# A change to a kernel

A Trainium2 kernel in raw Bass. Each change is traced through the code before it is run; then its result is given, and at the end why.

## The inputs

From the reference program:

~~~python
kernel_name = 'mk_hybrid_d1_jaxref_r8_847b2b'
~~~

The reference program's inputs, by name, type and shape:

~~~text
L0_attn_a_x: float32 [1, 1024, 256]
L0_attn_a_qkv_w: float32 [768, 256]
L0_attn_a_qkv_norm_w: float32 [256]
L0_attn_a_proj_w: float32 [256, 256]
L0_attn_a_proj_norm_w: float32 [256]
L0_attn_a_norm_w: float32 [256]
L0_attn_a_s: float32 [16]
L0_attn_b_wq: float32 [256, 256]
L0_attn_b_wk: float32 [256, 256]
L0_attn_b_wv: float32 [256, 256]
L0_attn_b_wo: float32 [256, 256]
L0_attn_b_fq1_w: float32 [16, 16]
L0_attn_b_fq1_b: float32 [16]
L0_attn_b_fq2_w: float32 [16, 16]
L0_attn_b_fq2_b: float32 [16]
L0_attn_b_fk1_w: float32 [16, 16]
L0_attn_b_fk1_b: float32 [16]
L0_attn_b_fk2_w: float32 [16, 16]
L0_attn_b_fk2_b: float32 [16]
L0_attn_b_norm_w: float32 [16]
L0_ffn_router_w: float32 [256, 8]
L0_ffn_router_b: float32 [8]
L0_ffn_expert_w: float32 [8, 256, 256]
L0_ffn_expert_b: float32 [8, 256]
L0_ffn_out_w: float32 [256, 256]
L0_ffn_out_b: float32 [256]
~~~

## The kernel

This version passes the check below. Parts that the changes do not touch are left out, as marked.

~~~python
from contextlib import ExitStack
import numpy as np
import concourse.bass as bass
from concourse import mybir
F32 = mybir.dt.float32
F32R = mybir.dt.float32r
U32 = mybir.dt.uint32
ALU = mybir.AluOpType
ACT = mybir.ActivationFunctionType
AX = mybir.AxisListType
P = 128
T = 1024
D = 256
KH = D // P
HEADS = 16
DH = D // HEADS
NT = T // P
E = 8
GROUPS = E * D // 512
# ... lines 20 to 25 left out
C_ID, C_ONE, C_CAUSAL, C_DIFF, C_BLOCK, C_TT, C_PAIR, C_IOTA, C_EVEN, C_ODD, C_SECOND, C_REV, C_END = (
    0, 128, 256, 384, 512, 640, 768, 896, 904, 905, 906, 907, 908)
S_DECAY, S_HNORM, S_ROUTER, S_S, S_END = 0, 2, 3, 19, 35
R_QKVN, R_NORM, R_PROJN, R_B1, R_B2, R_OUTB, R_RB, R_END = (
    0, 256, 512, 768, 1280, 1792, 2048, 2056)
def head_of(j, i):
    return 8 * (i // 2) + 2 * j + i % 2
def build(nc, x, cst, small, rows, wqkv, wproj, bdiag, wq, wk, wv, wo, wexp, bexp, wout, out):
    with ExitStack() as ctx:
        def sb(name, shape, dt=F32):
            return ctx.enter_context(nc.sbuf_tensor(name, shape, dt))
        def sem(name):
            return ctx.enter_context(nc.semaphore(name))
        def psum(name, shape):
            return ctx.enter_context(nc.psum_tensor(name, shape, F32))
        S = psum("S", [P, 4 * 512])
        TA = psum("TA", [P, 512])
        TF = psum("TF", [P, 512])
        EX = psum("EX", [P, 2, 512])
        xs = sb("xs", [P, NT, D])
        c = sb("c", [P, C_END])
        sm = sb("sm", [P, S_END])
        rw = sb("rw", [P, R_END])
        wqkv_f = sb("wqkv_f", [P, KH, 3 * D])
        wproj_f = sb("wproj_f", [P, KH, D])
# ... lines 51 to 56 stand in the diff
        wo_f = sb("wo_f", [P, KH, D])
        wo_s = sb("wo_s", [P, KH, D])
        wb_hi = sb("wb_hi", [P, KH, 5 * D], F32R)
# ... lines 60 to 64 left out
        we_hi = sb("we_hi", [P, KH, E * D], F32R)
        we_lo = sb("we_lo", [P, KH, E * D], F32R)
        be_f = sb("be_f", [2, E * D])
        be = sb("be", [P, E * D], F32R)
        pair = sb("pair", [P, P], F32R)
# ... lines 70 to 83 left out
        lam_p = sb("lam_p", [P, KH])
# ... lines 85 to 87 left out
        rs_a = sb("rs_a", [P, 1])
# ... lines 89 to 91 left out
        f1 = sb("f1", [P, 512])
        f2 = sb("f2", [P, 512])
        qk = sb("qk", [P, 512])
# ... lines 95 to 102 stand in the diff
        state_b = sb("state_b", [P, KH, P])
        sbd_a = sb("sbd_a", [P, KH, P])
        sbd_b = sb("sbd_b", [P, KH, P])
# ... lines 106 to 111 stand in the diff
        r2 = sb("r2", [P, HEADS])
        r2m = sb("r2m", [P, 1])
        z_hi = sb("z_hi", [P, D], F32R)
# ... lines 115 to 120 left out
        xn = sb("xn", [P, D])
        xr = sb("xr", [P, D])
        x_hi = sb("x_hi", [P, D], F32R)
        x_lo = sb("x_lo", [P, D], F32R)
# ... lines 125 to 135 left out
        tern_tmp = pr[:].rearrange("p s t -> p (s t)")[:, 0:KH * 3 * D]
# ... lines 137 to 140 left out
        ld_c, ld_sm, ld_rows, ld_x0, ld_x = sem("ld_c"), sem("ld_sm"), sem("ld_rows"), sem("ld_x0"), sem("ld_x")
        ld_norms = sem("ld_norms")
        ld_wqkv, ld_wproj, ld_b, ld_e, ld_be, ld_wout = (
            sem("ld_wqkv"), sem("ld_wproj"), sem("ld_b"), sem("ld_e"), sem("ld_be"), sem("ld_wout"))
        s_abs, s_sum, s_mean, s_scaled, s_lt, s_tern = (
            sem("s_abs"), sem("s_sum"), sem("s_mean"), sem("s_scaled"), sem("s_lt"), sem("s_tern"))
        s_neg, s_exp, s_decay, s_fill = sem("s_neg"), sem("s_exp"), sem("s_decay"), sem("s_fill")
        s_fold, s_bhi, s_blo, s_wos = sem("s_fold"), sem("s_bhi"), sem("s_blo"), sem("s_wos")
# ... lines 149 to 158 stand in the diff
        f_st, f_mv, f_u, f_rs, f_xn, f_xr, f_T, f_hi, f_lo, f_lg = (
            sem("f_st"), sem("f_mv"), sem("f_u"), sem("f_rs"), sem("f_xn"), sem("f_xr"), sem("f_T"), sem("f_hi"),
            sem("f_lo"), sem("f_lg"))
        f_g, f_d, f_th, f_ex, f_gelu, f_acc, f_aT, f_ahi, f_alo, f_y, f_x = (
# ... lines 163 to 173 stand in the diff
        def steps(eng, step, between):
            step(0, "a", "a", False, False)
            between()
            step(1, "a", "a", True, False)
            with eng.Fori(2, NT - 1) as n:
                step(n, "a", "a", True, True)
            step(NT - 1, "a", "b", True, True)
            with eng.Fori(NT, 2 * NT - 1) as n:
                step(n, "b", "b", True, True)
            step(2 * NT - 1, "b", None, True, True)
            step(2 * NT, None, None, True, True)
            step(2 * NT + 1, None, None, False, True)
        block = ctx.enter_context(nc.Block())
        @block.sync
        def _(sp):
# ... lines 189 to 206 left out
            sp.wait_ge(st_out, 16 * NT)
        @block.gpsimd
        def _(pool):
            pool.memset(mhalf[:], -0.5)
            pool.memset(state_a[:], 0.0)
            pool.memset(state_b[:], 0.0)
            pool.memset(sbd_a[:], 0.0)
            pool.memset(sbd_b[:], 0.0).then_inc(at_sbd, 1)
            pool.memset(be[:].bitcast(F32), 0.0).then_inc(s_fill, 1)
            pool.wait_ge(s_fill, 1)
            def start(kind, n):
                since(pool, at_v, n)
                since(pool, at_u, n + 1)
                if kind == "a":
                    pool.tensor_tensor(rs_a[:], var_a[:], mhalf[:, 0:1], ALU.pow).then_inc(s_pow, 1)
                    pool.wait_ge(s_pow, n + 1)
                    pool.tensor_tensor(rs_a[:], rs_a[:], wmean[:, 0:1], ALU.mult).then_inc(at_rs, 1)
# ... lines 224 to 230 stand in the diff
            def decayed_q(n):
                since(pool, at_qT, n + 1)
# ... lines 233 to 243 stand in the diff
                    pool.tensor_tensor(r2m[:], r2[:, 0:1], wmean[:, 1:2], ALU.mult).then_inc(at_r2, 1)
                else:
                    since(pool, at_u2, n + 1)
                    pool.tensor_tensor(r2[:], u2[:], mhalf[:], ALU.pow).then_inc(at_r2, 1)
            def own_heads(kind, n):
                since(pool, at_state, n + 1)
                state, sbd = (state_a, sbd_a) if kind == "a" else (state_b, sbd_b)
                pool.tensor_tensor(sbd[:], state[:], c[:, C_BLOCK:C_BLOCK + P].unsqueeze(1).to_broadcast([P, KH, P]),
                                   ALU.mult).then_inc(at_sbd, 1)
            def root_x(n):
                since(pool, f_u, n + 1)
                pool.tensor_tensor(rs_f[:], var_f[:], mhalf[:, 0:1], ALU.pow).then_inc(f_rs, 1)
            def biased_x(u):
# ... lines 257 to 266 stand in the diff
                if front == "a":
                    decayed_k(n + 1)
                if front == "b":
                    products(n + 1)
                if kind:
                    root_x(n)
                if front == "a":
                    decayed_q(n + 1)
            def between():
                pool.wait_ge(ld_rows, 16)
                pool.wait_ge(s_ehi, 1)
                pool.tensor_tensor(we_lo[:, 1, :], we_f[:, 1, :], we_hi[:, 1, :].bitcast(F32),
                                   ALU.subtract).then_inc(s_elo, 1)
            pool.wait_ge(ld_norms, 16)
# ... lines 281 to 286 stand in the diff
            pool.wait_ge(s_mean, 2)
            steps(pool, step, between)
        @block.scalar
        def _(act):
            act.wait_ge(ld_c, 16)
            act.wait_ge(s_neg, 2)
            for j in range(4):
                for i in range(4):
                    h = head_of(j, i)
                    act.activation(decay[:, 4 * j + i, :], c[:, C_DIFF:C_DIFF + P], ACT.Exp,
                                   scale=neg_s[:, h:h + 1])
            for k in range(KH):
                act.activation(lam_q[:, k, :], c[:, C_TT:C_TT + P], ACT.Exp, scale=neg_sf[:, k:k + 1])
            act.activation(lam_p[:], neg_sf[:], ACT.Exp, scale=float(P))
            act.activation(lam_k[:], neg_s[:], ACT.Exp, scale=c[:, C_REV:C_REV + 1]).then_inc(s_exp, 1)
            act.wait_ge(s_mean, 1)
            act.preload_act_table(ACT.Gelu_apprx_tanh)
            act.activation(tern_tmp, wqkv_f[:].rearrange("p k n -> p (k n)"), ACT.Copy,
                           scale=wscale[:, 0:1]).then_inc(s_scaled, 1)
            def second_ternary():
                act.wait_ge(s_mean, 2)
                act.activation(tern2, wproj_f[:].rearrange("p k n -> p (k n)"), ACT.Copy,
                               scale=wscale[:, 1:2]).then_inc(s_scaled, 1)
            def hi_h(n):
                since(act, at_hT, n + 1)
# ... lines 312 to 339 stand in the diff
                since(act, at_zT, n + 1)
                act.activation(z_hi[:], TA[:, 0:D], ACT.Copy).then_inc(at_zhi, 1)
            def tanh(u):
                since(act, f_d, u + 1)
                act.activation(th[:], dl[:], ACT.Tanh, scale=0.5).then_inc(f_th, 1)
            def gelu(u, g):
                since(act, f_acc, E * u - E + 2 * g + 2)
                since(act, f_ex, GROUPS * u + g + 1)
                act.activation(hb[:, g, :], EX[:, g % 2, :], ACT.Gelu_apprx_tanh).then_inc(f_gelu, 1)
            def hi_a(u):
                since(act, f_aT, u + 1)
# ... lines 351 to 378 stand in the diff
                act.wait_ge(ld_be, 16)
                act.wait_ge(s_fill, 1)
                act.activation(be[0:2, :], be_f[:], ACT.Copy).then_inc(s_be, 1)
                act.wait_ge(ld_wout, 16)
                act.activation(wout_hi[:], wout_f[:], ACT.Copy)
                act.wait_ge(ld_b, 16 * 5)
                act.activation(wb_hi[:, :, 4 * D:5 * D], wv_f[:], ACT.Copy)
                act.wait_ge(s_fold, 1)
                act.activation(wb_hi[:, :, 0:4 * D], S[:].rearrange("p (k n) -> p k n", k=KH), ACT.Copy)
                act.wait_ge(s_wos, 1)
                act.activation(wo_hi[:], wo_s[:], ACT.Copy).then_inc(s_bhi, 1)
            act.wait_ge(ld_wproj, 16)
# ... lines 391 to 397 stand in the diff
        @block.tensor
        def _(pe):
            pe.wait_ge(ld_c, 16)
            for m in range(2):
                pe.wait_ge(s_abs, m + 1)
                pe.matmul((TA, TF)[m][:, 0:1], c[:, C_ONE:C_ONE + P], absum[:, m:m + 1], start=True, stop=True).then_inc(s_sum, 1)
            def turn_h(n):
                since(pe, at_h, n + 1)
                for k in range(KH):
                    last = pe.transpose(S[:, P * k:P * k + P], hn[:, P * k:P * k + P], ident)
                last.then_inc(at_hT, 1)
            def project(kind, n):
                since(pe, at_hi, n + 1)
# ... lines 411 to 466 stand in the diff
            def project_out(kind, n):
                since(pe, at_zhi, n + 1)
                since(pe, at_zlo, n + 1)
                w_hi, w_lo = (wproj_t, None) if kind == "a" else (wo_hi, wo_lo)
                passes = [(z_hi, w_hi), (z_lo, w_hi)] + ([(z_hi, w_lo)] if w_lo is not None else [])
                for k in range(KH):
                    for i, (z, w) in enumerate(passes):
                        last = pe.matmul(TA[:, D:2 * D], z[:, P * k:P * k + P], w[:, k, :],
                                         start=(k == 0 and i == 0), stop=(k == KH - 1 and i == len(passes) - 1))
# ... lines 476 to 484 stand in the diff
                since(pe, f_lo, u + 1)
                for k in range(KH):
                    for i, (h, w) in enumerate(((x_hi, wr_hi), (x_hi, wr_lo), (x_lo, wr_hi))):
# ... lines 488 to 504 stand in the diff
            def mix_out(u):
                since(pe, f_ahi, u + 1)
# ... lines 507 to 553 stand in the diff
                        for f in range(KH):
                            last = pe.matmul(S[:, 1024 * k + D * m + P * f:1024 * k + D * m + P * f + P],
                                             w[:, f, P * k:P * k + P], bd[:, m, :], start=True, stop=True)
                last.then_inc(s_fold, 1)
# ... lines 558 to 562 left out
            turn_h(0)
            project("a", 0)
            turn_qk(0)
# ... lines 566 to 568 left out
        def _(dve):
# ... lines 570 to 590 left out
            def prep(kind, n):
                xt = tile_of(kind, n)
                dve.bn_stats(st_a[:], xt).then_inc(at_st, 1)
                since(dve, at_st, n + 1)
                dve.sem_inc(passed, 1)
                dve.bn_aggr(mv_a[:], st_a[:]).then_inc(at_mv, 1)
                since(dve, at_mv, n + 1)
                if kind == "a":
                    dve.tensor_scalar(var_a[:], mv_a[:, 1:2], 1.0 + EPS32, LN_EPS * EPS32, ALU.mult,
                                      ALU.add).then_inc(at_u, 1)
                    since(dve, at_hT, n)
                    dve.scalar_tensor_tensor(out=hn[:], in0=xt, scalar=mv_a[:, 0:1], in1=rw[:, R_QKVN:R_QKVN + D],
                                             op0=ALU.subtract, op1=ALU.mult).then_inc(at_h, 1)
                else:
                    dve.tensor_scalar(var_a[:], mv_a[:, 1:2], LN_EPS, None, ALU.add).then_inc(at_u, 1)
                    since(dve, at_hT, n)
                    dve.tensor_scalar(hn[:], xt, mv_a[:, 0:1], None, ALU.subtract).then_inc(at_h, 1)
            def lo_h(n):
                since(dve, at_hi, n + 1)
                dve.tensor_tensor(h_lo[:], S[:, 0:D], h_hi[:].bitcast(F32), ALU.subtract).then_inc(at_lo, 1)
            def features(n):
                since(dve, at_rs, n + 1)
                since(dve, at_proj, n + 1)
                dve.scalar_tensor_tensor(out=f1[:], in0=S[:, 0:512], scalar=rs_a[:, 0:1], in1=rw[:, R_B1:R_B1 + 512],
# ... lines 615 to 620 stand in the diff
                    m = (decay[:, 8 * half:8 * half + 8, :] if kind == "a" else
                         causal.unsqueeze(1).to_broadcast([P, 8, P]))
                    dve.tensor_tensor(pr[:, 8 * half:8 * half + 8, :],
# ... lines 624 to 638 stand in the diff
                    since(dve, at_u1, n + 1)
# ... lines 640 to 649 stand in the diff
                    since(dve, at_r2, n + 1)
# ... lines 651 to 656 stand in the diff
            def residual_a(kind, n):
                xt = tile_of(kind, n)
                since(dve, f_xr, n)
                since(dve, at_y, n + 1)
                if kind == "a":
                    since(dve, at_r2, n + 1)
                    dve.scalar_tensor_tensor(out=xc[:], in0=TA[:, D:2 * D], scalar=r2m[:, 0:1], in1=xt,
                                             op0=ALU.mult, op1=ALU.add).then_inc(at_x, 1)
                else:
                    dve.tensor_tensor(xc[:], TA[:, D:2 * D], xt, ALU.add).then_inc(at_x, 1)
            def stats_x(u):
# ... lines 668 to 670 left out
                dve.sem_inc(passed, 1)
                dve.bn_aggr(mv_f[:], st_f[:]).then_inc(f_mv, 1)
                since(dve, f_mv, u + 1)
                dve.tensor_scalar(var_f[:], mv_f[:, 1:2], LN_EPS, None, ALU.add).then_inc(f_u, 1)
            def norm_x(u):
                since(dve, f_T, u)
                since(dve, f_rs, u + 1)
# ... lines 678 to 685 stand in the diff
                since(dve, f_g, G_STEPS * u + 1)
                dve.sem_inc(passed, 1)
                dve.max(m8[:], lg[:]).then_inc(f_g, 1)
                since(dve, f_g, G_STEPS * u + 2)
                dve.tensor_tensor(dl[:], m8[:, 0:1], m8[:, 1:2], ALU.subtract).then_inc(f_d, 1)
                dve.max_index(ix[:], m8[:], lg[:]).then_inc(f_g, 1)
                since(dve, f_g, G_STEPS * u + 3)
                dve.tensor_copy(ixf[:], ix[:, 0:2]).then_inc(f_g, 1)
                since(dve, f_th, u + 1)
                dve.tensor_scalar(g12[:, 0:1], th[:], 0.5, 0.5, ALU.mult, ALU.add)
                dve.tensor_scalar(g12[:, 1:2], th[:], -0.5, 0.5, ALU.mult, ALU.add).then_inc(f_g, 1)
                since(dve, f_g, G_STEPS * u + 5)
                for i in range(2):
                    dve.tensor_scalar(oh[:, i, :], c[:, C_IOTA:C_IOTA + E], ixf[:, i:i + 1], g12[:, i:i + 1],
                                      ALU.is_equal, ALU.mult).then_inc(f_g, 1)
                since(dve, f_g, G_STEPS * u + 7)
                dve.tensor_tensor(gates[:], oh[:, 0, :], oh[:, 1, :], ALU.add).then_inc(f_g, 1)
                since(dve, f_g, G_STEPS * u + 8)
            def combine(u, g):
                since(dve, f_gelu, GROUPS * u + g + 1)
                for e in (2 * g, 2 * g + 1):
                    h = hb[:, g, D * (e % 2):D * (e % 2) + D]
                    if e == 0:
                        since(dve, f_aT, u)
                        dve.tensor_scalar(acc[:, 0, :], h, gates[:, 0:1], None, ALU.mult).then_inc(f_acc, 1)
                    else:
                        since(dve, f_acc, E * u + e)
                        dve.scalar_tensor_tensor(out=acc[:, e % 2, :], in0=h, scalar=gates[:, e:e + 1],
                                                 in1=acc[:, (e + 1) % 2, :], op0=ALU.mult, op1=ALU.add).then_inc(f_acc, 1)
            def lo_a(u):
                since(dve, f_ahi, u + 1)
                dve.tensor_tensor(a_lo[:], TF[:, 0:D], a_hi[:].bitcast(F32), ALU.subtract).then_inc(f_alo, 1)
            def residual_f(u):
# ... lines 719 to 756 stand in the diff
                if mix:
                    combine(n - 1, 2)
                if kind:
                    norm_x(n)
            def between():
                dve.wait_ge(s_ehi, 1)
                dve.tensor_tensor(we_lo[:, 0, :], we_f[:, 0, :], we_hi[:, 0, :].bitcast(F32),
                                  ALU.subtract).then_inc(s_elo, 1)
                dve.wait_ge(ld_b, 16 * 5)
                dve.tensor_scalar(wo_s[:], wo_f[:], sm[:, S_HNORM:S_HNORM + 1], None, ALU.mult).then_inc(s_wos, 1)
                dve.wait_ge(s_be, 1)
                dve.scalar_tensor_tensor(out=be[0:2, :], in0=be[0:2, :].bitcast(F32),
                                         scalar=c[0:2, C_SECOND:C_SECOND + 1], in1=be_f[:], op0=ALU.mult,
                                         op1=ALU.add).then_inc(s_be, 1)
# ... lines 771 to 774 left out
                dve.tensor_tensor(wb_lo[:, :, 4 * D:5 * D], wv_f[:], wb_hi[:, :, 4 * D:5 * D].bitcast(F32),
                                  ALU.subtract)
                dve.tensor_tensor(wb_lo[:, :, 0:4 * D], S[:].rearrange("p (k n) -> p k n", k=KH),
                                  wb_hi[:, :, 0:4 * D].bitcast(F32), ALU.subtract)
                dve.wait_ge(s_wos, 1)
                dve.tensor_tensor(wo_lo[:], wo_s[:], wo_hi[:].bitcast(F32), ALU.subtract).then_inc(s_blo, 1)
# ... lines 781 to 784 left out
            prep("a", 0)
            ternary(0, tern_tmp, KH * 3 * D, wqkv_t[:].rearrange("p k n -> p (k n)"))
# ... lines 787 to 796 stand in the diff
    return np.ascontiguousarray(a.reshape(KH, P, -1).transpose(1, 0, 2))
def constants():
# ... lines 799 to 804 left out
    a[:, C_BLOCK:C_BLOCK + P] = p // DH == t // DH
# ... lines 806 to 813 left out
def kernel(**inputs):
# ... lines 815 to 817 left out
    A, B, F = "L0_attn_a_", "L0_attn_b_", "L0_ffn_"
# ... lines 819 to 832 left out
    experts = a[F + "expert_w"].transpose(1, 0, 2).reshape(D, E * D)
# ... lines 834 to 847 left out
~~~

## The check

Each version is built for the chip and then run in the instruction-level simulator with its race detector on. The run must end, and the outputs must be finite and agree with the reference within bounds. A version can fail by a data race, a semaphore race, a deadlock, NaN or inf, wrong values, a read of memory that it has not written, or a refusal by the build. The simulator fills memory that was never written with NaN and refuses most reads of bytes that still belong to an earlier tile. The race detector takes semaphore waits and drains, with what follows from them, as order. Queue order serves between TensorE's matmuls and transposes, except in the row-tile case below; on another engine it does not order a compute instruction's write after an earlier compute instruction's read, whatever the distance. It also counts as data races, when nothing orders them, two engines on one PSUM bank and 32-partition quadrant, reads included; two matmuls from different row tiles of one tiling mode into one bank and quadrant; and two Pool instructions in which different Q7 cores both read or both write the same 16 partitions, the cores being counted from each operand's start partition. A wait on an engine's compute instruction covers its earlier compute instructions. Most reads of SBUF or PSUM bytes last written under another tensor's name are refused, padding included.

## Change 1, to the kernel above

~~~diff
--- before.py
+++ after.py
@@ -51,6 +51,7 @@
         wqkv_t = sb("wqkv_t", [P, KH, 3 * D], F32R)
         wproj_t = sb("wproj_t", [P, KH, D], F32R)
         bd = sb("bd", [P, 4, P])
+        norm2 = sb("norm2", [P, D])
         wq_n = sb("wq_n", [P, KH, D])
         wk_n = sb("wk_n", [P, KH, D])
         wv_f = sb("wv_f", [P, KH, D])
@@ -95,8 +96,8 @@
         v = sb("v", [P, D])
         qT = sb("qT", [P, KH, P])
         qTl = sb("qTl", [P, KH, P])
-        kTe = sb("kTe", [P, KH, P])
-        kTo = sb("kTo", [P, KH, P])
+        kT = sb("kT", [P, 2, KH, P])
+        o_sb = sb("o_sb", [P, D])
         kl = sb("kl", [P, D])
         pr = sb("pr", [P, SLOTS, P])
         state_a = sb("state_a", [P, KH, P])
@@ -106,6 +107,7 @@
         z1 = sb("z1", [P, D])
         z2 = sb("z2", [P, D])
         sq = sb("sq", [P, D])
+        sq2 = sb("sq2", [P, D])
         sums = sb("sums", [P, 2])
         u1 = sb("u1", [P, 1])
         u2 = sb("u2", [P, HEADS])
@@ -149,10 +151,10 @@
         s_ehi, s_elo, s_be = sem("s_ehi"), sem("s_elo"), sem("s_be")
         at_st, at_mv, at_u, at_rs, at_h, at_hT, at_hi, at_lo = (
             sem("at_st"), sem("at_mv"), sem("at_u"), sem("at_rs"), sem("at_h"), sem("at_hT"), sem("at_hi"), sem("at_lo"))
-        at_proj, at_f, at_qk, at_v, at_qkT, at_qT, at_kT, at_ql, at_kl = (
-            sem("at_proj"), sem("at_f"), sem("at_qk"), sem("at_v"), sem("at_qkT"), sem("at_qT"), sem("at_kT"),
+        at_proj, at_projv, at_f, at_qk, at_v, at_turned, at_qT, at_kT, at_ql, at_kl = (
+            sem("at_proj"), sem("at_projv"), sem("at_f"), sem("at_qk"), sem("at_v"), sem("at_turned"), sem("at_qT"), sem("at_kT"),
             sem("at_ql"), sem("at_kl"))
-        at_sc, at_p, at_o, at_state, at_sbd = sem("at_sc"), sem("at_p"), sem("at_o"), sem("at_state"), sem("at_sbd")
+        at_sc, at_p, at_kv, at_ocopy, at_o, at_state, at_sbd = sem("at_sc"), sem("at_p"), sem("at_kv"), sem("at_ocopy"), sem("at_o"), sem("at_state"), sem("at_sbd")
         at_sq, at_z1, at_u1, at_u2, at_r2, at_z2, at_zT, at_zhi, at_zlo, at_y, at_x = (
             sem("at_sq"), sem("at_z1"), sem("at_u1"), sem("at_u2"), sem("at_r2"), sem("at_z2"), sem("at_zT"),
             sem("at_zhi"), sem("at_zlo"), sem("at_y"), sem("at_x"))
@@ -163,11 +165,12 @@
             sem("f_g"), sem("f_d"), sem("f_th"), sem("f_ex"), sem("f_gelu"), sem("f_acc"), sem("f_aT"), sem("f_ahi"),
             sem("f_alo"), sem("f_y"), sem("f_x"))
         passed, s_pow, s_pow2, s_sq2 = sem("passed"), sem("s_pow"), sem("s_pow2"), sem("s_sq2")
-        st_out = sem("st_out")
+        st_out, s_norm2 = sem("st_out"), sem("s_norm2")
         ident = c[:, C_ID:C_ID + P]
         causal = c[:, C_CAUSAL:C_CAUSAL + P]
         out_t = out[0].rearrange("(t p) d -> t p d", p=P)
         x_t = x[0].rearrange("(t p) d -> p t d", p=P)
+        G_STEPS = 8
         def since(eng, s, n):
             if not isinstance(n, int) or n > 0:
                 eng.wait_ge(s, n)
@@ -224,7 +227,7 @@
                 else:
                     pool.tensor_tensor(rs_a[:], var_a[:], mhalf[:, 0:1], ALU.pow).then_inc(at_rs, 1)
             def decayed_k(n):
-                since(pool, at_qk, n + 1)
+                since(pool, at_qk, 2 * n + 2)
                 pool.tensor_tensor(kl[:].rearrange("p (h d) -> p h d", d=DH),
                                    qk[:, D:2 * D].rearrange("p (h d) -> p h d", d=DH),
                                    lam_k[:].unsqueeze(2).to_broadcast([P, HEADS, DH]), ALU.mult).then_inc(at_kl, 1)
@@ -233,11 +236,9 @@
                 pool.tensor_tensor(qTl[:], qT[:], lam_q[:], ALU.mult).then_inc(at_ql, 1)
             def products(n):
                 since(pool, at_f, n - NT + 1)
-                pool.tensor_tensor(qk[:], f1[:], f2[:], ALU.mult).then_inc(at_qk, 1)
+                pool.tensor_tensor(qk[:, 0:D], f1[:, 0:D], f2[:, 0:D], ALU.mult).then_inc(at_qk, 1)
             def norms(kind, n):
                 if kind == "a":
-                    since(pool, at_z1, n + 1)
-                    pool.tensor_tensor(z2[:], z1[:], rw[:, R_PROJN:R_PROJN + D], ALU.mult).then_inc(at_z2, 1)
                     since(pool, at_u2, n + 1)
                     pool.tensor_tensor(r2[:, 0:1], u2[:, 0:1], mhalf[:, 0:1], ALU.pow).then_inc(s_pow2, 1)
                     pool.wait_ge(s_pow2, n + 1)
@@ -257,10 +258,10 @@
                 since(pool, f_x, u)
                 pool.tensor_tensor(xr[:], xc[:], rw[:, R_OUTB:R_OUTB + D], ALU.add).then_inc(f_xr, 1)
             def step(n, kind, front, mix, tail):
+                if front:
+                    start(front, n + 1)
                 if mix:
                     biased_x(n - 1)
-                if front:
-                    start(front, n + 1)
                 if kind:
                     norms(kind, n)
                     own_heads(kind, n)
@@ -281,6 +282,8 @@
             pool.wait_ge(ld_c, 16)
             pool.wait_ge(s_exp, 1)
             pool.wait_ge(s_mean, 1)
+            pool.tensor_tensor(norm2[:], rw[:, R_NORM:R_NORM + D], rw[:, R_PROJN:R_PROJN + D],
+                               ALU.mult).then_inc(s_norm2, 1)
             start("a", 0)
             decayed_k(0)
             decayed_q(0)
@@ -312,28 +315,27 @@
                 act.activation(h_hi[:], S[:, 0:D], ACT.Copy).then_inc(at_hi, 1)
             def hi_x(u):
                 since(act, f_T, u + 1)
-                act.activation(x_hi[:], TF[:, 0:D], ACT.Copy).then_inc(f_hi, 1)
+                act.activation(x_hi[:], TF[:, D:2 * D], ACT.Copy).then_inc(f_hi, 1)
             def evac_qkv(kind, n):
                 since(act, at_rs, n + 1)
-                since(act, at_proj, n + 1)
-                if kind == "a":
-                    act.activation(qk[:], S[:, 0:2 * D], ACT.Copy, scale=rs_a[:, 0:1]).then_inc(at_qk, 1)
-                    act.activation(v[:], S[:, 512:512 + D], ACT.Copy, scale=rs_a[:, 0:1]).then_inc(at_v, 1)
-                else:
-                    act.activation(v[:], S[:, 1024:1024 + D], ACT.Copy, scale=rs_a[:, 0:1]).then_inc(at_v, 1)
-            def evac_qkT(n):
-                since(act, at_qkT, n + 1)
+                if kind == "a":
+                    since(act, at_proj, n + 1)
+                    act.activation(qk[:, 0:D], S[:, 0:D], ACT.Copy, scale=rs_a[:, 0:1]).then_inc(at_qk, 1)
+                    act.activation(qk[:, D:2 * D], S[:, D:2 * D], ACT.Copy, scale=rs_a[:, 0:1]).then_inc(at_qk, 1)
+                v0 = 2 * D if kind == "a" else 4 * D
+                since(act, at_projv, n + 1)
+                act.activation(v[:], S[:, v0:v0 + D], ACT.Copy, scale=rs_a[:, 0:1]).then_inc(at_v, 1)
+            def evac_qT(n):
+                since(act, at_turned, 2 * n + 1)
                 act.activation(qT[:], S[:, 1536:1536 + D].rearrange("p (k t) -> p k t", k=KH), ACT.Copy).then_inc(at_qT, 1)
-                act.activation(kTe[:], S[:, 1536 + D:2048].rearrange("p (k t) -> p k t", k=KH), ACT.Copy,
-                               scale=c[:, C_EVEN:C_EVEN + 1])
-                act.activation(kTo[:], S[:, 1536 + D:2048].rearrange("p (k t) -> p k t", k=KH), ACT.Copy,
-                               scale=c[:, C_ODD:C_ODD + 1]).then_inc(at_kT, 1)
             def squares(kind, n):
                 since(act, at_o, n + 1)
                 if kind == "a":
-                    act.activation(sq[:], TA[:, 0:D], ACT.Square, accum_out=sums[:, 0:1]).then_inc(at_sq, 1)
+                    act.activation(o_sb[:], TA[:, 0:D], ACT.Copy).then_inc(at_ocopy, 1)
+                    since(act, at_ocopy, n + 1)
+                    act.activation(sq[:], o_sb[:], ACT.Square, accum_out=sums[:, 0:1]).then_inc(at_sq, 1)
                     since(act, at_z1, n + 1)
-                    act.activation(sq[:], z1[:], ACT.Square, accum_out=sums[:, 1:2]).then_inc(s_sq2, 1)
+                    act.activation(sq2[:], z1[:], ACT.Square, accum_out=sums[:, 1:2]).then_inc(s_sq2, 1)
                 else:
                     act.activation(sq[:], TA[:, 0:D], ACT.Square).then_inc(at_sq, 1)
             def hi_z(n):
@@ -351,28 +353,28 @@
                 act.activation(a_hi[:], TF[:, 0:D], ACT.Copy).then_inc(f_ahi, 1)
             def step(n, kind, front, mix, tail):
                 if tail:
+                    gelu(n - 2, 3)
+                if mix:
+                    hi_x(n - 1)
+                if mix:
+                    tanh(n - 1)
+                    gelu(n - 1, 0)
+                if tail:
                     hi_a(n - 2)
-                if mix:
-                    hi_x(n - 1)
-                    tanh(n - 1)
+                if front:
+                    hi_h(n + 1)
                 if kind:
                     squares(kind, n)
                 if mix:
-                    gelu(n - 1, 0)
-                if front:
-                    hi_h(n + 1)
-                if mix:
                     gelu(n - 1, 1)
+                if front:
+                    evac_qkv(front, n + 1)
                 if kind:
                     hi_z(n)
                 if front:
-                    evac_qkv(front, n + 1)
+                    evac_qT(n + 1)
                 if mix:
                     gelu(n - 1, 2)
-                if front:
-                    evac_qkT(n + 1)
-                if mix:
-                    gelu(n - 1, 3)
             def between():
                 act.activation(wr_hi[:], sm[:, S_ROUTER:S_ROUTER + KH * E].rearrange("p (k e) -> p k e", k=KH), ACT.Copy)
                 act.activation(pair[:], c[:, C_PAIR:C_PAIR + P], ACT.Copy)
@@ -391,7 +393,7 @@
             second_ternary()
             hi_h(0)
             evac_qkv("a", 0)
-            evac_qkT(0)
+            evac_qT(0)
             act.wait_ge(ld_e, 16)
             act.activation(we_hi[:], we_f[:], ACT.Copy).then_inc(s_ehi, 1)
             steps(act, step, between)
@@ -411,56 +413,66 @@
                 since(pe, at_lo, n + 1)
                 w_hi, w_lo, width = (wqkv_t, None, 3 * D) if kind == "a" else (wb_hi, wb_lo, 5 * D)
                 passes = [(h_hi, w_hi), (h_lo, w_hi)] + ([(h_hi, w_lo)] if w_lo is not None else [])
-                for k in range(KH):
-                    for i, (h, w) in enumerate(passes):
-                        for n0 in range(0, width, 512):
-                            n1 = min(n0 + 512, width)
-                            last = pe.matmul(S[:, n0:n1], h[:, P * k:P * k + P], w[:, k, n0:n1],
-                                             start=(k == 0 and i == 0), stop=(k == KH - 1 and i == len(passes) - 1))
-                last.then_inc(at_proj, 1)
+                for n0, n1, done in ((0, width - D, at_proj), (width - D, width, at_projv)):
+                    for k in range(KH):
+                        for i, (h, w) in enumerate(passes):
+                            for c0 in range(n0, n1, 512):
+                                c1 = min(c0 + 512, n1)
+                                last = pe.matmul(S[:, c0:c1], h[:, P * k:P * k + P], w[:, k, c0:c1],
+                                                 start=(k == 0 and i == 0), stop=(k == KH - 1 and i == len(passes) - 1))
+                    last.then_inc(done, 1)
             def turn_qk(n):
-                since(pe, at_qk, n + 1)
-                for i in range(4):
-                    last = pe.transpose(S[:, 1536 + P * i:1536 + P * i + P], qk[:, P * i:P * i + P], ident)
-                last.then_inc(at_qkT, 1)
-            def scores(n, half):
+                since(pe, at_qk, 2 * n + 2)
+                since(pe, at_state, n)
+                for base, m in ((1536, 0), (0, 1)):
+                    for f in range(KH):
+                        last = pe.transpose(S[:, base + P * f:base + P * f + P],
+                                            qk[:, D * m + P * f:D * m + P * f + P], ident)
+                    last.then_inc(at_turned, 1)
+            def scores(n, half, u=None):
                 if half == 0:
                     since(pe, at_qT, n + 1)
                     since(pe, at_kT, n + 1)
                     since(pe, at_v, n + 1)
-                for i in range(4):
-                    for j in (2 * half, 2 * half + 1):
-                        kT = kTe if i % 2 == 0 else kTo
-                        rows_j = slice(32 * j, 32 * j + 32)
-                        last = pe.matmul(S[:, 512 * j + P * i:512 * j + P * i + P], kT[rows_j, i // 2, :],
-                                         qT[rows_j, i // 2, :], start=True, stop=True)
-                last.then_inc(at_sc, 1)
+                for m in range(8):
+                    i, j = m // 2, 2 * half + m % 2
+                    rows_j = slice(32 * j, 32 * j + 32)
+                    last = pe.matmul(S[:, 512 * j + P * i:512 * j + P * i + P], kT[rows_j, i % 2, i // 2, :],
+                                     qT[rows_j, i // 2, :], start=True, stop=True)
+                    if m == 7:
+                        last.then_inc(at_sc, 1)
+                    elif u is not None:
+                        expert(u, GROUPS - 1, m)
             def cross(kind, n):
                 since(pe, at_x, n)
                 since(pe, at_sbd, n + 1)
-                q, k, sbd = (qT, None, sbd_b) if kind == "b" else (qTl, kl, sbd_a)
+                q, sbd = (qT, sbd_b) if kind == "b" else (qTl, sbd_a)
                 if kind == "a":
                     since(pe, at_ql, n + 1)
-                    since(pe, at_kl, n + 1)
                 for f in range(KH):
                     pe.matmul(TA[:, P * f:P * f + P], q[:, f, :], sbd[:, f, :], start=(f == 0), stop=False,
                               skip_group_check=True)
+            def products_kv(kind, n):
+                if kind == "a":
+                    since(pe, at_kl, n + 1)
                 for f in range(KH):
                     lhs = qk[:, D + P * f:D + P * f + P] if kind == "b" else kl[:, P * f:P * f + P]
-                    pe.matmul(TA[:, D + P * f:D + P * f + P], lhs, v[:, P * f:P * f + P], start=False, stop=True,
-                              skip_group_check=True)
-            def heads(n, half):
+                    last = pe.matmul(S[:, 1536 + P * f:1536 + P * f + P], lhs, v[:, P * f:P * f + P],
+                                     start=True, stop=True)
+                last.then_inc(at_kv, 1)
+            def heads(n, half, u=None):
                 since(pe, at_p, 2 * n + 1 + half)
-                for j in (2 * half, 2 * half + 1):
-                    for i in range(4):
-                        h = head_of(j, i)
-                        last = pe.matmul(TA[:, DH * h:DH * h + DH], pr[:, 4 * j + i, :], v[:, DH * h:DH * h + DH],
-                                         start=False, stop=True, skip_group_check=True)
+                for m in range(8):
+                    j, i = 2 * half + m // 4, m % 4
+                    h = head_of(j, i)
+                    last = pe.matmul(TA[:, DH * h:DH * h + DH], pr[:, 4 * j + i, :], v[:, DH * h:DH * h + DH],
+                                     start=False, stop=True, skip_group_check=True)
+                    if m < 7 and u is not None:
+                        expert(u, half, m)
                 if half == 1:
                     last.then_inc(at_o, 1)
             def turn_z(n):
                 since(pe, at_z2, n + 1)
-                since(pe, at_state, n + 1)
                 for k in range(KH):
                     last = pe.transpose(TA[:, P * k:P * k + P], z2[:, P * k:P * k + P], ident)
                 last.then_inc(at_zT, 1)
@@ -476,9 +488,8 @@
                 last.then_inc(at_y, 1)
             def turn_x(u):
                 since(pe, f_xn, u + 1)
-                since(pe, f_x, u)
                 for k in range(KH):
-                    last = pe.transpose(TF[:, P * k:P * k + P], xn[:, P * k:P * k + P], ident)
+                    last = pe.transpose(TF[:, D + P * k:D + P * k + P], xn[:, P * k:P * k + P], ident)
                 last.then_inc(f_T, 1)
             def router(u):
                 since(pe, f_hi, u + 1)
@@ -488,17 +499,25 @@
                         last = pe.matmul(TF[:, D:D + E], h[:, P * k:P * k + P], w[:, k, :],
                                          start=(k == 0 and i == 0), stop=(k == KH - 1 and i == 2))
                 last.then_inc(f_lg, 1)
+            def expert(u, g, m):
+                cols = slice(512 * g, 512 * g + 512)
+                if m == 0:
+                    since(pe, f_gelu, GROUPS * u + g - 1)
+                    pe.matmul(EX[:, g % 2, :], pair[:], be[:, cols], start=True, stop=False)
+                else:
+                    k, i = (m - 1) // 3, (m - 1) % 3
+                    h, w = ((x_hi, we_hi), (x_hi, we_lo), (x_lo, we_hi))[i]
+                    last = pe.matmul(EX[:, g % 2, :], h[:, P * k:P * k + P], w[:, k, cols],
+                                     start=False, stop=(m == 6))
+                    if m == 6:
+                        last.then_inc(f_ex, 1)
             def experts(u, g):
-                since(pe, f_gelu, GROUPS * u + g - 1)
-                cols = slice(512 * g, 512 * g + 512)
-                pe.matmul(EX[:, g % 2, :], pair[:], be[:, cols], start=True, stop=False)
-                for k in range(KH):
-                    for i, (h, w) in enumerate(((x_hi, we_hi), (x_hi, we_lo), (x_lo, we_hi))):
-                        last = pe.matmul(EX[:, g % 2, :], h[:, P * k:P * k + P], w[:, k, cols],
-                                         start=False, stop=(k == KH - 1 and i == 2))
-                last.then_inc(f_ex, 1)
-            def turn_a(u):
+                for m in range(7):
+                    expert(u, g, m)
+            def turn_a(u, last_tile):
                 since(pe, f_acc, E * u + E)
+                if not last_tile:
+                    since(pe, f_g, G_STEPS * (u + 1) + 1)
                 for k in range(KH):
                     last = pe.transpose(TF[:, P * k:P * k + P], acc[:, 1, P * k:P * k + P], ident)
                 last.then_inc(f_aT, 1)
@@ -507,47 +526,49 @@
                 since(pe, f_alo, u + 1)
                 for k in range(KH):
                     for i, (h, w) in enumerate(((a_hi, wout_hi), (a_hi, wout_lo), (a_lo, wout_hi))):
-                        last = pe.matmul(TF[:, D:2 * D], h[:, P * k:P * k + P], w[:, k, :],
+                        last = pe.matmul(TF[:, 0:D], h[:, P * k:P * k + P], w[:, k, :],
                                          start=(k == 0 and i == 0), stop=(k == KH - 1 and i == 2))
                 last.then_inc(f_y, 1)
             def step(n, kind, front, mix, tail):
                 if kind:
-                    scores(n, 0)
+                    scores(n, 0, n - 2 if tail else None)
+                elif tail:
+                    experts(n - 2, GROUPS - 1)
+                if mix:
+                    turn_x(n - 1)
+                if kind:
+                    scores(n, 1)
+                if mix:
+                    router(n - 1)
+                if kind:
+                    cross(kind, n)
+                    heads(n, 0, n - 1 if mix else None)
+                elif mix:
+                    experts(n - 1, 0)
                 if tail:
-                    turn_a(n - 2)
-                if kind:
-                    scores(n, 1)
-                    cross(kind, n)
+                    turn_a(n - 2, not mix)
+                if front:
+                    turn_h(n + 1)
+                if kind:
+                    heads(n, 1, n - 1 if mix else None)
+                    products_kv(kind, n)
+                elif mix:
+                    experts(n - 1, 1)
+                if front:
+                    project(front, n + 1)
                 if tail:
                     mix_out(n - 2)
-                if mix:
-                    turn_x(n - 1)
-                if kind:
-                    heads(n, 0)
-                if mix:
-                    router(n - 1)
-                if kind:
-                    heads(n, 1)
-                if mix:
-                    experts(n - 1, 0)
-                if front:
-                    turn_h(n + 1)
-                if mix:
-                    experts(n - 1, 1)
                 if kind:
                     turn_z(n)
-                if front:
-                    project(front, n + 1)
+                if mix:
+                    experts(n - 1, 2)
+                if front:
+                    turn_qk(n + 1)
                 if kind:
                     project_out(kind, n)
-                if mix:
-                    experts(n - 1, 2)
-                if front:
-                    turn_qk(n + 1)
-                if mix:
-                    experts(n - 1, 3)
             def between():
                 pe.wait_ge(ld_b, 16 * 5)
+                since(pe, at_qT, 2)
                 since(pe, at_kT, 2)
                 for k in range(KH):
                     for m, w in enumerate((wq_n, wk_n, wq_n, wk_n)):
@@ -615,6 +636,14 @@
                                          op0=ALU.mult, op1=ALU.add)
                 dve.scalar_tensor_tensor(out=f2[:], in0=S[:, 512:1024], scalar=rs_a[:, 0:1],
                                          in1=rw[:, R_B2:R_B2 + 512], op0=ALU.mult, op1=ALU.add).then_inc(at_f, 1)
+                since(dve, at_f, n - NT + 1)
+                dve.tensor_tensor(qk[:, D:2 * D], f1[:, D:2 * D], f2[:, D:2 * D], ALU.mult).then_inc(at_qk, 1)
+            def even_odd_k(n):
+                since(dve, at_turned, 2 * n + 2)
+                dve.tensor_tensor(kT[:].rearrange("p e k t -> p e (k t)"),
+                                  S[:, 0:D].unsqueeze(1).to_broadcast([P, 2, D]),
+                                  c[:, C_EVEN:C_EVEN + 2].unsqueeze(2).to_broadcast([P, 2, D]),
+                                  ALU.mult).then_inc(at_kT, 1)
             def mask(kind, n, half):
                 if True:
                     since(dve, at_sc, 2 * n + 1 + half)
@@ -624,15 +653,11 @@
                                       S[:, 1024 * half:1024 * half + 1024].rearrange("p (s t) -> p s t", t=P), m,
                                       ALU.mult).then_inc(at_p, 1)
             def outputs(kind, n):
-                since(dve, at_sq, n + 1)
-                if kind == "a":
-                    dve.tensor_tensor(z1[:], TA[:, 0:D], rw[:, R_NORM:R_NORM + D], ALU.mult).then_inc(at_z1, 1)
-                    since(dve, at_sbd, n + 1)
-                    for f in range(KH):
-                        last = dve.scalar_tensor_tensor(
-                            out=state_a[:, f, :], in0=state_a[:, f, :], scalar=lam_p[:, f:f + 1],
-                            in1=TA[:, D + P * f:D + P * f + P], op0=ALU.mult, op1=ALU.add)
-                    last.then_inc(at_state, 1)
+                if kind == "a":
+                    since(dve, at_ocopy, n + 1)
+                    dve.tensor_tensor(z2[:], o_sb[:], norm2[:], ALU.mult).then_inc(at_z2, 1)
+                    dve.tensor_tensor(z1[:], o_sb[:], rw[:, R_NORM:R_NORM + D], ALU.mult).then_inc(at_z1, 1)
+                    since(dve, at_sq, n + 1)
                     dve.tensor_scalar(u1[:], sums[:, 0:1], EPS32 / D, EPS32 * NORM_EPS / QK_SCALE ** 2, ALU.mult,
                                       ALU.add).then_inc(at_u1, 1)
                     since(dve, s_sq2, n + 1)
@@ -640,10 +665,8 @@
                     dve.scalar_tensor_tensor(out=u2[:, 0:1], in0=sums[:, 1:2], scalar=1.0 / D, in1=u1[:],
                                              op0=ALU.mult, op1=ALU.add).then_inc(at_u2, 1)
                 else:
+                    since(dve, at_sq, n + 1)
                     dve.tensor_reduce(u2[:], sq[:].rearrange("p (h d) -> p h d", d=DH), AX.X, ALU.add).then_inc(at_u1, 1)
-                    since(dve, at_sbd, n + 1)
-                    dve.tensor_tensor(state_b[:], state_b[:], TA[:, D:2 * D].rearrange("p (f t) -> p f t", f=KH),
-                                      ALU.add).then_inc(at_state, 1)
                     since(dve, at_u1, n + 1)
                     dve.tensor_scalar(u2[:], u2[:], 1.0 / DH, HEAD_EPS / QK_SCALE ** 2, ALU.mult,
                                       ALU.add).then_inc(at_u2, 1)
@@ -651,6 +674,18 @@
                     dve.tensor_tensor(z2[:].rearrange("p (h d) -> p h d", d=DH),
                                       TA[:, 0:D].rearrange("p (h d) -> p h d", d=DH),
                                       r2[:].unsqueeze(2).to_broadcast([P, HEADS, DH]), ALU.mult).then_inc(at_z2, 1)
+            def add_state(kind, n):
+                since(dve, at_sbd, n + 1)
+                since(dve, at_kv, n + 1)
+                if kind == "a":
+                    for f in range(KH):
+                        last = dve.scalar_tensor_tensor(
+                            out=state_a[:, f, :], in0=state_a[:, f, :], scalar=lam_p[:, f:f + 1],
+                            in1=S[:, 1536 + P * f:1536 + P * f + P], op0=ALU.mult, op1=ALU.add)
+                    last.then_inc(at_state, 1)
+                else:
+                    dve.tensor_tensor(state_b[:], state_b[:], S[:, 1536:1536 + D].rearrange("p (f t) -> p f t", f=KH),
+                                      ALU.add).then_inc(at_state, 1)
             def lo_z(n):
                 since(dve, at_zhi, n + 1)
                 dve.tensor_tensor(z_lo[:], TA[:, 0:D], z_hi[:].bitcast(F32), ALU.subtract).then_inc(at_zlo, 1)
@@ -678,8 +713,7 @@
                 dve.tensor_scalar(xn[:], xc[:], mv_f[:, 0:1], rs_f[:, 0:1], ALU.subtract, ALU.mult).then_inc(f_xn, 1)
             def lo_x(u):
                 since(dve, f_hi, u + 1)
-                dve.tensor_tensor(x_lo[:], TF[:, 0:D], x_hi[:].bitcast(F32), ALU.subtract).then_inc(f_lo, 1)
-            G_STEPS = 8
+                dve.tensor_tensor(x_lo[:], TF[:, D:2 * D], x_hi[:].bitcast(F32), ALU.subtract).then_inc(f_lo, 1)
             def choose(u):
                 since(dve, f_lg, u + 1)
                 dve.tensor_tensor(lg[:], TF[:, D:D + E], rw[:, R_RB:R_RB + E], ALU.add).then_inc(f_g, 1)
@@ -719,38 +753,39 @@
                 xt = xf[:, u, :] if isinstance(u, int) else xf[:, bass.ds(u, 1), :]
                 since(dve, f_xr, u + 1)
                 since(dve, f_y, u + 1)
-                dve.tensor_tensor(xt, TF[:, D:2 * D], xr[:], ALU.add).then_inc(f_x, 1)
+                dve.tensor_tensor(xt, TF[:, 0:D], xr[:], ALU.add).then_inc(f_x, 1)
             def step(n, kind, front, mix, tail):
+                if kind:
+                    mask(kind, n, 0)
+                if mix:
+                    lo_x(n - 1)
                 if tail:
                     combine(n - 2, 3)
                 if kind:
-                    mask(kind, n, 0)
+                    mask(kind, n, 1)
+                if mix:
+                    choose(n - 1)
                 if tail:
                     lo_a(n - 2)
-                if kind:
-                    mask(kind, n, 1)
+                if front:
+                    prep(front, n + 1)
                 if tail:
                     residual_f(n - 2)
-                if mix:
-                    lo_x(n - 1)
-                    choose(n - 1)
-                if front == "b":
-                    since(dve, f_x, n + 2 - NT)
-                    dve.sem_inc(passed, 1)
-                if front:
-                    prep(front, n + 1)
-                if kind:
+                if front:
+                    lo_h(n + 1)
+                if mix:
+                    combine(n - 1, 0)
+                if kind:
+                    add_state(kind, n)
                     outputs(kind, n)
-                if front:
-                    lo_h(n + 1)
-                if mix:
-                    combine(n - 1, 0)
-                if kind:
-                    lo_z(n)
                 if mix:
                     combine(n - 1, 1)
                 if front == "b":
                     features(n + 1)
+                if kind:
+                    lo_z(n)
+                if front:
+                    even_odd_k(n + 1)
                 if kind:
                     residual_a(kind, n)
                     stats_x(n)
@@ -787,10 +822,12 @@
             mean_magnitude(1, ld_wproj, wproj_f, D * D)
             lo_h(0)
             ternary(1, tern2, KH * D, wproj_t[:].rearrange("p k n -> p (k n)"))
+            even_odd_k(0)
             dve.wait_ge(s_exp, 1)
             dve.tensor_tensor(decay[:], decay[:], causal.unsqueeze(1).to_broadcast([P, SLOTS, P]),
                               ALU.mult).then_inc(s_decay, 1)
             dve.wait_ge(s_decay, 1)
+            dve.wait_ge(s_norm2, 1)
             dve.wait_ge(ld_x, 16)
             steps(dve, step, between)
 def halves(a):
~~~

### Trace

1. The hunks in order.
 - Buffers: `norm2`, `o_sb` and `sq2` are added. `kTe`/`kTo` become `kT[P,2,KH,P]`.
 - Semaphores: `at_projv`, `at_turned`, `at_kv`, `at_ocopy` and `s_norm2` are added, `at_qkT` goes, and `at_qk` now rises by 2 per tile. `G_STEPS` moves up.
 - Pool: `decayed_k` waits `2 * n + 2`. `products` makes only the q half. `norms` loses z2. `start` precedes `biased_x`. `norm2` is computed once.
 - ACT: `hi_x` reads `TF[:, D:2 * D]`. `evac_qkv` is split, `evac_qT` replaces `evac_qkT`, `squares` copies to `o_sb`, and the step order is new.
 - PE: `project` runs in two parts. `turn_qk` writes S banks 3 and 0. Experts are interleaved into scores and heads. `products_kv` writes S bank 3. `turn_x` writes the upper half of TF, and `mix_out` the lower half. The step order is new.
 - DVE: `even_odd_k` and `add_state` are new, `features` makes the k half, the `f_x` wait before `prep("b")` is removed, and the step order is new.
 - Prologue: `even_odd_k(0)` and a wait on `s_norm2` are added.

2. Setup. Does `norm2` read loaded rows? It follows `pool.wait_ge(ld_norms, 16)`; which columns that load fills is left out. DVE waits `s_norm2` before `steps`, so the first z2 reads a written `norm2`. `even_odd_k(0)` needs `at_turned` 2, from `turn_qk(0)`, which needs `at_qk` 2, from ACT's two copies in `evac_qkv("a", 0)`. Those need `at_rs` 1 from Pool's `start("a", 0)` and `at_proj`; `lo_h(0)` precedes on DVE. Nothing circular is printed.

3. `even_odd_k` operands: the output is [P,2,256], in0 is `S[:, 0:D]` broadcast, and in1 is `c` columns 904 and 905, which are `C_EVEN` and `C_ODD`. One PSUM input on VectorE is allowed (the Trainium skill's PSUM page allows at most one). `kT[rows_j, i % 2, i // 2, :]` picks even for i = 0, 2. The shapes and values fit.

4. Step 0 (n=0, front "a", no mix, no tail). PE: scores 0 and 1, cross, heads 0, `turn_h(1)`, heads 1, `products_kv`, `project("a", 1)`, `turn_z(0)`, `turn_qk(1)`, `project_out`. DVE: masks, `prep(1)`, `lo_h(1)`, `add_state(0)`, `outputs(0)`, `lo_z(0)`, `even_odd_k(1)`, `residual_a(0)`. `project("a", 1)` waits `since(pe, at_lo, n + 1)` = 2. `lo_h(0)` and `lo_h(1)` give 2, and nothing before `lo_h(1)` on DVE needs `project("a", 1)`. This step advances.

5. S banks in that step. `products_kv` writes bank 3 after heads 1 waited `at_p` 2n+2, so mask 1 has read it. `turn_qk(n + 1)` rewrites bank 3 after `since(pe, at_state, n)`, so `add_state` has read it. It writes bank 0 after `at_qk`, so the evacuations are over. While ACT reads bank 3 for qT, PE writes bank 0, which is a different bank. No collision.

6. `at_qk` in kind "b" is incremented by Pool and DVE. Could one engine run ahead and meet 2n+2 alone? Pool's `products` for the next tile waits the next `at_f`, which DVE issues after its own `at_qk`, and a wait on an engine's compute instruction covers its earlier compute instructions. Both increments are needed each time.

7. TF without the `f_x` wait in `turn_x`: `turn_x(n - 1)` at step n waits `f_xn` n, from `norm_x(n - 1)` late in DVE's step n-1, behind `residual_f(n - 3)`. That covers the last read of TF. `turn_a` waits `f_g` at `G_STEPS * (u + 1) + 1`, so `choose` has read the logits in the same bank. The removed `f_x` wait before `prep("b")` concerned tiles written steps earlier, and later self waits of DVE cover it.

8. Step 1 (n=1, mix, no tail). PE: scores, `turn_x(0)`, `router(0)`, cross, heads with experts 0 and 1, `project("a", 2)` and so on. `project("a", 2)` waits `at_lo` 3. DVE reaches `lo_h(2)` after masks, `lo_x(0)`, `choose(0)` and `prep("a", 2)`; `residual_f` is skipped because tail is False. `choose(0)` needs `tanh(0)`, which ACT issues before `gelu(0, 0)`. Hence `at_lo` reaches 3, and the step proceeds.

9. Step 2 is the first trip of `eng.Fori(2, NT - 1)`: kind "a", front "a", mix and tail True. The DVE list is
 `mask 0, lo_x(1), combine(0, 3), mask 1, choose(1), lo_a(0), prep("a", 3), residual_f(0), lo_h(3), ...`
 and the PE list is
 `scores 0 with expert(0, 3), turn_x(1), scores 1, router(1), cross, heads 0, turn_a(0), turn_h(3), heads 1, products_kv, project("a", 3), mix_out(0), ...`.
 Question: can `residual_f(0)` finish before `lo_h(3)`?

10. `residual_f(0)` holds `since(dve, f_y, u + 1)`, so DVE waits `f_y` >= 1. The only increment of `f_y` is the last matmul of `mix_out`, `last.then_inc(f_y, 1)`. No earlier step has tail, so `f_y` is 0 until `mix_out(0)` runs.

11. On PE, `mix_out(0)` stands after
 `if front:` / `project(front, n + 1)`.
 `project("a", 3)` opens with `since(pe, at_lo, n + 1)`, here `at_lo` >= 4. `at_lo` rises only in `lo_h`. `lo_h(0)`, `lo_h(1)` and `lo_h(2)` give 3, and the fourth is `lo_h(3)`, directly behind `residual_f(0)` in DVE's list.

12. Could PE pass the wait? The Trainium skill's TensorE page says the reorder window only pulls LDWEIGHTS ahead and keeps matmuls in program order, so `mix_out(0)` cannot go before `project("a", 3)`. DVE is strict FIFO by the same page, so `lo_h(3)` cannot pass `residual_f(0)`. The cycle is: DVE at `f_y` 1 waits for PE's `mix_out(0)`; PE at `at_lo` 4 waits for DVE's `lo_h(3)`.

13. The old order checks this reading. There `mix_out(n - 2)` stood directly after `cross`, well before `project(front, n + 1)`, so `f_y` came without `lo_h(n + 1)`. The new PE list moves `mix_out` behind `project`, while DVE keeps `residual_f` ahead of `lo_h`. No other engine increments `at_lo` or `f_y` in the printed lines.

14. Remaining places, briefly. `x_hi` is rewritten by `hi_x(n - 1)` after `gelu(n - 2, 3)` waited `f_ex`, so expert 3 has read it. `o_sb` is rewritten after ACT waited the previous `at_z1`, so DVE has read it. `z1` is rewritten after DVE waited `s_sq2`. TA is clear of the state update now, so dropping `at_state` from `turn_z` follows.

15. Weighing: no race or unwritten read was found in steps 0 and 1, and the wait cycle at n=2 holds on every schedule, because it rests on two program orders and two semaphores with a single producer each. The forecast is a hang of PE against DVE in the first loop trip, with ACT and Pool stopping behind them.

Verdict before the run: it deadlocks (chance of passing: 3 in 100).

### Result

The version deadlocked.

~~~text
DeadlockException: Deadlock detected!
simulate(): machine quiescent with 27 timeline(s) still parked — deadlock:
  core 0 I-170: parked on SemWait { wait: SyncWait { sync_type: semaphore, id: 185, ant_name: Some("f_x"), wait_mode: sem_ge_reg, wait_value: None, wait_reg: Some("Pool_tmp_167") }, receive_overhead_ns: 35 }
  core 0 I-2232: parked on SemWait { wait: SyncWait { sync_type: semaphore, id: 185, ant_name: Some("f_x"), wait_mode: sem_ge_reg, wait_value: None, wait_reg: Some("SP_tmp_73") }, receive_overhead_ns: 0 }
  core 0 I-2265: parked on SemWait { wait: SyncWait { sync_type: semaphore, id: 184, ant_name: Some("f_y"), wait_mode: sem_ge_reg, wait_value: None, wait_reg: Some("DVE_tmp_1683") }, receive_overhead_ns: 11 }
  core 0 I-389: parked on SemWait { wait: SyncWait { sync_type: semaphore, id: 155, ant_name: Some("at_z1"), wait_mode: sem_ge_reg, wait_value: None, wait_reg: Some("Activation_tmp_382") }, receive_overhead_ns: 8 }
  core 0 I-920: parked on SemWait { wait: SyncWait { sync_type: semaphore, id: 136, ant_name: Some("at_lo"), wait_mode: sem_ge_reg, wait_value: None, wait_reg: Some("PE_tmp_891") }, receive_overhead_ns: 29 }
[cut]
~~~

## Trying a fix

Steps 9 to 13 found this: I-2265 (`DVE_tmp_1683`) waits for `f_y` in `residual_f`, I-920 (`PE_tmp_891`) for `at_lo` in `project`. The printed part is cut. DVE must issue `lo_h(n + 1)` before `residual_f(n - 2)`; that keeps the change's PE order.

~~~diff
--- before.py
+++ after.py
@@ -770,8 +770,7 @@
                 if front:
                     prep(front, n + 1)
+                    lo_h(n + 1)
                 if tail:
                     residual_f(n - 2)
-                if front:
-                    lo_h(n + 1)
                 if mix:
                     combine(n - 1, 0)
~~~

`lo_h(n + 1)` needs only `turn_h` and `hi_h`, both ahead of `project`, so `mix_out` runs and `f_y` arrives. `residual_f` still precedes `norm_x`, which guards TF, and `f_x` then frees `biased_x` before `norms`. No count or space changes. The "b" tiles were written steps before `prep` reads them. The remaining risk is a race in the later steps that the deadlock hid, or one resting on left-out lines. Chance of passing: 86 in 100.

The patched version passed the check.

The pass confirms that the wait cycle is gone and that it hid no second fault the check finds; it was not run on a chip. The patch cures the fault with no wait added. It gives up `residual_f` ahead of `lo_h`. "DVE must issue" is too strong: `mix_out` before `project` would also break the cycle. "needs only `turn_h` and `hi_h`" omits `prep`, whose `at_h` `turn_h` awaits. No other place needs mending.

## Why change 1 failed

The rule: a wait may not stand ahead of the instruction that its own producer needs, when both engines keep program order. It comes from the code's step lists and the TensorE page, by which matmuls stay in order and DVE is strict FIFO. Before the change, `mix_out(n - 2)` right after `cross`, ahead of `project`, protected these lines. A chip would hang likewise.

The trace in hindsight. Steps 9 to 12 decided it and hold, as does step 15's forecast that ACT and Pool stop behind PE and DVE.

Step 2 left open which columns `ld_norms` covers. The patched version's pass shows that `norm2` is computed from loaded rows. The claims of steps 5 to 7 and 14 about later trips were untested by the stop, and the patched version's pass agrees with them under the check. The trace named no second fault, and the patched version showed none.

To carry over. When a change reorders the step lists of several engines, take each kind of trip, among them the first in which every flag is true, and check, for each wait that moved or whose producer moved, that its producer does not stand behind another wait whose producer follows the first wait on the waiting engine.
